# A change to a kernel

A Trainium2 kernel in raw Bass. Each change is traced through the code before it is run; then its result is given, and at the end why.

## The inputs

The reference program's inputs, by name, type and shape:

~~~text
x: float32 [16, 256, 128]
ctx_1024: float32 [16, 64, 128]
L0_xattn_Wq: float32 [128, 128]
L0_xattn_bq: float32 [128]
L0_xattn_Wk: float32 [128, 128]
L0_xattn_bk: float32 [128]
L0_xattn_Wv: float32 [128, 128]
L0_xattn_bv: float32 [128]
L0_xattn_Wo: float32 [128, 128]
L0_xattn_bo: float32 [128]
L0_ffn_Wr: float32 [128, 8]
L0_ffn_br: float32 [8]
L0_ffn_W1: float32 [8, 128, 512]
L0_ffn_b1: float32 [8, 512]
L0_ffn_W2: float32 [8, 512, 128]
L0_ffn_b2: float32 [8, 128]
~~~

## The kernel

This version passes the check below. Parts that the changes do not touch are left out, as marked.

~~~python
import numpy as np
import concourse.bass as bass
from concourse import mybir
from contextlib import ExitStack
F32 = mybir.dt.float32
F32R = mybir.dt.float32r
U32 = mybir.dt.uint32
ALU = mybir.AluOpType
ACT = mybir.ActivationFunctionType
AX_X = mybir.AxisListType.X
P = 128
HEADS = 16
SLOTS = 4
EPS = 1e-5
_WIDTHS = [("ident", P), ("wq_t", P), ("wk_t", P), ("wr", 8), ("bq_col", 1), ("bk_col", 1), ("head_mask", SLOTS),
           ("half_mask", 2), ("max_rows", 2), ("v_fill", 32), ("wv_t", P), ("wo_t", P),
           ("bv_rep", P), ("bo_row", P), ("br_row", 8)]
COL = {}
_at = 0
for _name, _w in _WIDTHS:
    COL[_name] = (_at, _at + _w)
    _at += _w
CONST_W = _at
FIRST_W = COL["wv_t"][0]
def xattn_moe_kernel(nc, x, ctx_t, consts, experts, out):
    B, TOK, D = x.shape
    KEYS = ctx_t.shape[2]
    QT = TOK // P
    HD = D // HEADS
    FC = 4
    F = FC * P
    NE = experts.shape[0]
    HALF = P // 2
    GROUPS = 4
    PAIRS = HEADS // 2
    SCALE = 1.0 / float(np.sqrt(np.float32(HD)))
    assert D == P and QT == 2 and 2 * KEYS == P and HD == 8 and SLOTS == 4 and B == 16
    with ExitStack() as ctx:
        def sb(name, shape, dt=F32):
            return ctx.enter_context(nc.sbuf_tensor(name, shape, dt))
        def psum(name):
            return ctx.enter_context(nc.psum_tensor(name, [P, 2, TOK], F32))
        def sem(name):
            return ctx.enter_context(nc.semaphore(name))
        QB = 3
        cst = sb("cst", [P, CONST_W])
        ctx_sb = sb("ctx_sb", [P, B, KEYS])
        x_sb = sb("x_sb", [P, B, QT, D])
        minus_half = sb("minus_half", [P, QT])
        minus_one = sb("minus_one", [P, QT])
        eps_sb = sb("eps_sb", [P, QT])
        zeros = sb("zeros", [P, TOK])
        table_in = sb("table_in", [P, QT])
        stats1 = sb("stats1", [P, 2, QT, 6])
        mv1 = sb("mv1", [P, B, QT, 2])
        rstd1 = sb("rstd1", [P, B, QT, 1])
        ve1 = sb("ve1", [P, B, QT, 1])
        nm1 = sb("nm1", [P, B, QT, 1])
        shift1 = sb("shift1", [P, B, QT, 1])
        stats2 = sb("stats2", [P, 2, QT, 6])
        mv2 = sb("mv2", [P, 2, QT, 2])
        rstd2 = sb("rstd2", [P, 2, QT, 1])
        ve2 = sb("ve2", [P, 2, QT, 1])
        xn1 = sb("xn1", [P, B, QT, D])
        xn1_t = sb("xn1_t", [P, TOK])
        q_parts = sb("q_parts", [P, 2, 2, TOK], F32R)
        q_stack = sb("q_stack", [P, QB, SLOTS, TOK], F32R)
        k_parts = sb("k_parts", [P, 2, B * KEYS], F32R)
        k_stack = sb("k_stack", [P, SLOTS, B * KEYS])
        k_all = sb("k_all", [P, SLOTS, B * KEYS], F32R)
# ... lines 71 to 90 left out
        EW = F + FC + F + D
# ... lines 92 to 94 left out
        bank_a, bank_b, bank_c, bank_d, bank_e, bank_f, bank_g, bank_q = [psum(f"bank_{k}") for k in "abcdefgq"]
        MAX_BANK = [bank_a, bank_b, bank_c, bank_d]
        SCORE_BANK = [bank_e, bank_f, bank_a, bank_b]
        UP_BANK = [bank_c, bank_d]
        def const(name):
            a, b = COL[name]
            return cst[:, a:b]
        def const_col(name, k):
            a = COL[name][0] + k
            return cst[:, a:a + 1]
        def b1_of(par, c):
            return ew[:, par, F + c:F + c + 1]
        def w2_of(par, c):
            return ew[:, par, F + FC + c * D:F + FC + (c + 1) * D]
        def b2_of(par):
            return ew[:, par, F + FC + F:EW]
        def flat(bank):
            return bank.rearrange("p a t -> p (a t)")
        XLOADS = [0, 1, 2, 4, 10, B]
        PIECE = 4
        CLOADS = [0, 4, 8, B]
        STATS_AT = {-3: (0,), -2: (1,), 0: (2, 3), 1: (4, 5), 2: (6, 7), **{t: (t + 5,) for t in range(3, B - 5)}}
        SCALE_AT = {-3: ((0, 1),), -2: ((1, 2),), 0: ((2, 3),), 1: ((3, 4),), 2: ((4, 6),), 3: ((6, 8),),
                    **{t: ((t + 4, t + 5),) for t in range(4, B - 4)}}
        XN_AT = {1: (3,), 2: (4,), 3: (5,), 4: (6, 7), **{t: (t + 3,) for t in range(5, B - 3)}}
        LATE = 1
        ENDING = 2
        V_AT = {1: 1, 2: 2, 3: 3}
        FILLERS = {1: 2, 2: 1, 3: 1, 4: 2}
        RAMP = 5
        def late(n):
            return n < LATE
        def ending(n):
            return n >= ENDING
        ON_DVE = 2
        x_in = [sem(f"x_in{k}") for k in range(len(XLOADS) - 1)]
        cst_in = [sem(f"cst_in{k}") for k in range(2)]
        ctx_in = [sem(f"ctx_in{k}") for k in range(len(CLOADS) - 1)]
        kstack_in = [sem(f"kstack_in{k}") for k in range(3)]
        qstack_in = [sem(f"qstack_in{k}") for k in range(QB)]
        max_in = [sem(f"max_in{k}") for k in range(QB)]
        up_in = [sem(f"up_in{k}") for k in range(2)]
        down_in = [sem(f"down_in{k}") for k in range(2)]
# ... lines 138 to 146 left out
        bo_done = sem("bo_done")
# ... lines 148 to 163 left out
        xn1t_done = sem("xn1t_done")
        qhi_done = sem("qhi_done")
# ... lines 166 to 174 left out
        q_proj = sem("q_proj")
        smax_done = sem("smax_done")
# ... lines 177 to 192 left out
        rstd1_done = sem("rstd1_done")
# ... lines 194 to 199 left out
        STEPS = range(-3, B + 6)
        def maxt_bank(n):
            return bank_d if n < RAMP else bank_f
        def live(n):
            return 0 <= n < B
        KGROUPS = [(0, PIECE), (PIECE, 2 * PIECE), (2 * PIECE, B)]
        def k_bank(g):
            return flat(bank_f) if g == 2 else bank_g[:, 1, :]
        def k_cols(g):
            return slice(KGROUPS[g][0] * KEYS, KGROUPS[g][1] * KEYS)
        def v_bank(c):
            return bank_g[:, c // 3, :]
        def cols_of(c):
            return slice(c * PIECE * KEYS, (c + 1) * PIECE * KEYS)
        block = ctx.enter_context(nc.Block())
        @block.sync
        def _(sp):
            def load_x(k):
                a, b = XLOADS[k], XLOADS[k + 1]
                sp.dma_start(x_sb[:, a:b], x[a:b].rearrange("b (p q) d -> p b q d", q=QT)).then_inc(x_in[k], 16)
            load_x(0)
            sp.dma_start(ctx_sb[:, 0:CLOADS[1]], ctx_t[0:CLOADS[1]].rearrange("b p k -> p b k")).then_inc(ctx_in[0], 16)
            load_x(1)
            load_x(2)
            def stack_k(g):
                cols = k_cols(g)
                if g == 0:
                    sp.wait_ge(kzero_dve, 1)
                else:
                    sp.wait_ge(kzero_pool, 1)
                sp.wait_ge(khi_done, g + 1)
                for row in range(2):
                    sp.dma_start(k_stack[row::4, :, cols], k_parts[:, 0, cols].bitcast(F32)
                                 ).then_inc(kstack_in[g], 16)
                sp.wait_ge(klo_done, g + 1)
                sp.dma_start(k_stack[2::4, :, cols], k_parts[:, 1, cols].bitcast(F32)).then_inc(kstack_in[g], 16)
# ... lines 236 to 247 left out
            def stack_q_low(n):
                buf = n % QB
                sp.wait_ge(qlo_done, n + 1)
                sp.dma_start(q_stack[1::4, buf].bitcast(F32), q_parts[:, n % 2, 1, :].bitcast(F32)
                             ).then_inc(qstack_in[buf], 16)
            def stack_max(n):
                buf = n % QB
                sp.wait_ge(maxt_done, n + 1)
                if n >= QB:
                    sp.wait_ge(s_done, GROUPS * (n - QB + 1))
                sp.dma_start(q_stack[3::32, buf].bitcast(F32), negmax_t[:, n % 2, :].bitcast(F32)
                             ).then_inc(max_in[buf], 16)
            def split_heads(n):
                sp.wait_ge(heads_out, n + 1)
                if n >= 2:
                    sp.wait_ge(inv_done, n - 1)
                sp.dma_start(denom[:, n % 2], heads_sb[1::2]).then_inc(denom_in, 16)
                if n >= 2:
                    sp.wait_ge(attn_done, n - 1)
                sp.dma_start(numer[:, n % 2], heads_sb[0::2]).then_inc(numer_in, 16)
            def load_expert(n):
                par = n % 2
                sp.wait_ge(id_done, n + 1)
                if n >= 2:
                    sp.wait_ge(down_done, n - 1)
                    sp.wait_ge(x1b2_done, n - 1)
                e = sp.value_load(expert_id[0:1, par, 0:1], min_val=0, max_val=NE - 1)
                for a, b, landed in ((0, F + FC, up_in), (F + FC, EW, down_in)):
                    sp.dma_start(ew[:, par, a:b], experts[bass.ds(e, 1), :, a:b].rearrange("o p c -> p (o c)")
                                 ).then_inc(landed[par], 16)
            def store_y(n):
                par = n % 2
                sp.wait_ge(y_done, n + 1)
                sp.dma_start(out[n:n + 1].rearrange("b (p q) d -> p (b q d)", q=QT),
                             y_sb[:, par].rearrange("p q d -> p (q d)")).then_inc(y_out[par], 16)
            for t in STEPS:
# ... lines 284 to 297 left out
                if live(t - 4) and late(t - 4):
                    load_expert(t - 4)
                if t == -2:
                    stack_k(0)
                if t == -1:
                    load_x(3)
                if t == 2:
                    load_x(4)
                if t == 0:
                    stack_k(1)
                if t == 1:
                    stack_k(2)
            for par in range(2):
                sp.wait_ge(y_out[par], 16 * (B // 2))
        @block.gpsimd
        def _(pool):
            nc.gpsimd.memset(zeros[:], 0.0).then_inc(zeros_set, 1)
            nc.gpsimd.memset(minus_half[:], -0.5).then_inc(half_set, 1)
            nc.gpsimd.memset(eps_sb[:], EPS).then_inc(half_set, 1)
            nc.gpsimd.memset(minus_one[:], -1.0).then_inc(half_set, 1)
            nc.gpsimd.memset(k_stack[:, :, 4 * KEYS:], 0.0).then_inc(kzero_pool, 1)
            def zero_q():
                nc.gpsimd.memset(q_stack[:, 2].bitcast(F32), 0.0).then_inc(qzero_pool, 1)
            def scale1(a, b):
                group = slice(a, b)
                def like(c):
                    return c[:].unsqueeze(1).unsqueeze(3).to_broadcast([P, b - a, QT, 1])
                pool.wait_ge(st1_done, b)
                nc.gpsimd.tensor_tensor(ve1[:, group], mv1[:, group, :, 1:2], like(eps_sb), ALU.add
                                        ).then_inc(ve1_done, b - a)
                pool.wait_ge(ve1_done, b)
                nc.gpsimd.tensor_tensor(rstd1[:, group], ve1[:, group], like(minus_half), ALU.pow
                                        ).then_inc(rstd1_done, b - a)
                if a >= ON_DVE:
                    nc.gpsimd.tensor_tensor(nm1[:, group], mv1[:, group, :, 0:1], like(minus_one), ALU.mult
                                            ).then_inc(nm1_done, b - a)
                    pool.wait_ge(nm1_done, b - ON_DVE)
                    pool.wait_ge(rstd1_done, b)
                    nc.gpsimd.tensor_tensor(shift1[:, group], nm1[:, group], rstd1[:, group], ALU.mult
                                            ).then_inc(shift1_done, b - a)
            def norm2(n):
                par = n % 2
                pool.wait_ge(st2_done, n + 1)
                nc.gpsimd.tensor_tensor(ve2[:, par], mv2[:, par, :, 1:2], eps_sb[:].unsqueeze(2), ALU.add
                                        ).then_inc(ve2_done, 1)
                pool.wait_ge(ve2_done, n + 1)
                nc.gpsimd.tensor_tensor(rstd2[:, par], ve2[:, par], minus_half[:].unsqueeze(2), ALU.pow
                                        ).then_inc(rstd2_done, 1)
                pool.wait_ge(rstd2_done, n + 1)
                if n >= 2:
                    pool.wait_ge(tr2_done, n - 1)
                for q in range(QT):
                    nc.gpsimd.tensor_scalar(xn2[:, par, q, :], x1[:, n % 3, q, :], mv2[:, par, q, 0:1],
                                            rstd2[:, par, q, :], ALU.subtract, ALU.mult).then_inc(xn2_done, 1)
            def diag_k(c, h):
                some = slice(PIECE * c, PIECE * (c + 1))
                pool.wait_ge(kstack_in[min(c, 2)], 16 * 3)
                nc.gpsimd.tensor_scalar(k_diag[:, :, some, h, :],
                                        k_stack[:, :, cols_of(c)].rearrange("p s (b k) -> p s b k", k=KEYS),
                                        const_col("half_mask", h), const_col("max_rows", h), ALU.mult, ALU.add
                                        ).then_inc(kdiag_done, 1)
            def fill_v(c):
                mine = v_all[:, PIECE * c:PIECE * (c + 1)].rearrange("p b c r k -> p (b c) (r k)")
                nc.gpsimd.tensor_copy(mine, const("v_fill").unsqueeze(1).to_broadcast([P, PIECE * PAIRS, 32])
                                      ).then_inc(vfill_done, 1)
            def add_bo(n):
                if n == 0:
                    pool.wait_ge(bo_done, 1)
                if n >= 2:
                    pool.wait_ge(x1_done, n - 1)
                nc.gpsimd.tensor_tensor(x_bo[:, n % 2], x_sb[:, n],
                                        bo_all[:].unsqueeze(1).to_broadcast([P, QT, D]), ALU.add
                                        ).then_inc(xbo_done, 1)
            def normalise_heads(n):
                pool.wait_ge(inv_done, n + 1)
                pool.wait_ge(numer_in, 16 * (n + 1))
                if n >= 1:
                    pool.wait_ge(o_proj, n)
                nc.gpsimd.tensor_tensor(attn_t[:], numer[:, n % 2], inv_sum[:], ALU.mult).then_inc(attn_done, 1)
            def add_b2(n):
                par = n % 2
                pool.wait_ge(down_in[par], 16 * (n // 2 + 1))
                if n >= 1:
                    pool.wait_ge(y_done, n)
                nc.gpsimd.tensor_tensor(x1_b2[:], x1[:, n % 3], b2_of(par).unsqueeze(1).to_broadcast([P, QT, D]),
                                        ALU.add).then_inc(x1b2_done, 1)
            pool.wait_ge(half_set, 3)
            for t in STEPS:
                if t == 0:
                    pool.wait_ge(xn1_dve, 2 * QT)
                    zero_q()
                    fill_v(0)
# ... lines 390 to 396 left out
                if live(t - 3):
                    normalise_heads(t - 3)
                if live(t - 5) and t > RAMP:
                    add_b2(t - 5)
                for a, b in SCALE_AT.get(t, ()):
                    scale1(a, b)
                if live(t - 2):
                    add_bo(t - 2)
                if live(t - 3):
                    norm2(t - 3)
                if live(t - 5) and t <= RAMP:
                    add_b2(t - 5)
                if t == 1:
# ... lines 410 to 414 left out
        def _(act):
            act.dma_start(cst[:, 0:FIRST_W], consts[:, 0:FIRST_W]).then_inc(cst_in[0], 16)
            act.dma_start(cst[:, FIRST_W:], consts[:, FIRST_W:]).then_inc(cst_in[1], 16)
            for k in (1, 2):
                some = slice(CLOADS[k], CLOADS[k + 1])
                act.dma_start(ctx_sb[:, some], ctx_t[some].rearrange("b p k -> p b k")).then_inc(ctx_in[k], 16)
            act.wait_ge(half_set, 1)
            nc.scalar.activation(table_in[:], minus_half[:], ACT.Exp)
            def high_k(g):
                act.wait_ge(k_proj, g + 1)
                nc.scalar.activation(k_parts[:, 0, k_cols(g)], k_bank(g), ACT.Identity, bias=const("bk_col")
                                     ).then_inc(khi_done, 1)
            def place_k(c, slots):
                act.wait_ge(khi_done, min(c, 2) + 1)
                for m in slots:
                    nc.scalar.activation(k_all[:, m, cols_of(c)], k_parts[:, 0, cols_of(c)].bitcast(F32), ACT.Copy,
                                         scale=const_col("head_mask", m)).then_inc(kall_act, 1)
            def v_of(c):
                act.wait_ge(v_proj, c + 1)
                act.wait_ge(vfill_done, c + 1)
                for h in range(2):
                    rows = slice(HALF * h, HALF * (h + 1))
                    mine = v_all[rows, PIECE * c:PIECE * (c + 1)].rearrange("p b c r k -> p (b c) r k")
                    nc.scalar.copy(mine[:, :, HD * h:HD * (h + 1), 0],
                                   v_bank(c)[rows].rearrange("p (c d) -> p c d", d=HD)).then_inc(v_act, 1)
            def normalise_x(n):
                act.wait_ge(shift1_done, n + 1 - ON_DVE)
                for q in range(QT):
                    nc.scalar.activation(xn1[:, n, q, :], x_sb[:, n, q, :], ACT.Identity, bias=shift1[:, n, q, :],
                                         scale=rstd1[:, n, q, :]).then_inc(xn1_act, 1)
            def high_q(n):
                par = n % 2
                act.wait_ge(q_proj, n + 1)
                if n >= 2:
                    act.wait_ge(qstack_in[(n - 2) % QB], 48 * ((n - 2) // QB + 1))
                    act.wait_ge(smax_done, n - 1)
                nc.scalar.activation(q_parts[:, par, 0, :], bank_q[:, 1, :], ACT.Identity,
                                     bias=const("bq_col")).then_inc(qhi_done, 1)
            def exp_group(n, g):
                act.wait_ge(s_done, GROUPS * n + g + 1)
                if g == 0 and n >= 1:
                    act.wait_ge(pv_done, n)
                nc.scalar.activation(probs_t[:, 2 * g:2 * g + 2, :], SCORE_BANK[g][:], ACT.Exp,
                                     scale=SCALE).then_inc(exp_done, 1)
            def copy_heads(n):
                act.wait_ge(pv_done, n + 1)
                if n >= 1:
                    act.wait_ge(numer_in, 16 * n)
                    act.wait_ge(denom_in, 16 * n)
                nc.scalar.copy(heads_sb[:], bank_g[:]).then_inc(heads_out, 1)
            def xn2_transposed(n):
                par = n % 2
                act.wait_ge(tr2_done, n + 1)
                if n >= 2:
                    act.wait_ge(up_done, 2 * (n - 1))
                    act.wait_ge(logit_done, n - 1)
                nc.scalar.activation(xn2_t[:, par, :], bank_f[:, 0, :], ACT.Identity,
                                     accum_out=tok_sum[:, par:par + 1]).then_inc(xn2t_done, 1)
            def max_transposed(n):
                par = n % 2
                act.wait_ge(tmax_done, n + 1)
                if n >= 2:
                    act.wait_ge(max_in[(n - 2) % QB], 16 * ((n - 2) // QB + 1))
                nc.scalar.copy(negmax_t[:, par, :], maxt_bank(n)[0:HEADS, 0, :]).then_inc(maxt_done, 1)
            def xn1_transposed(n):
                act.wait_ge(tr1_done, n + 1)
                if n >= 1:
                    act.wait_ge(q_proj, n)
                nc.scalar.copy(xn1_t[:], bank_e[:, 0, :]).then_inc(xn1t_done, 1)
            def relu(n, half):
                par = n % 2
                if half == 0:
                    act.wait_ge(up_in[par], 16 * (n // 2 + 1))
                    if n >= 1:
                        act.wait_ge(down_done, n)
                for c in (2 * half, 2 * half + 1):
                    act.wait_ge(up_done, 2 * n + half + 1)
                    nc.scalar.activation(hid_t[:, c, :], UP_BANK[half][:, c % 2, :], ACT.Relu,
                                         bias=b1_of(par, c)).then_inc(hid_done, 1)
            for t in STEPS:
# ... lines 495 to 498 left out
                    xn2_transposed(t - 4)
                if live(t - 2):
                    copy_heads(t - 2)
                if live(t + 1) and t < RAMP:
                    xn1_transposed(t + 1)
                    high_q(t + 1)
                if t == 0:
                    high_k(1)
                if live(t - 4) and late(t - 4):
                    xn2_transposed(t - 4)
                if live(t - 1):
                    exp_group(t - 1, 0)
                    exp_group(t - 1, 1)
# ... lines 512 to 526 left out
                    relu(t - 5, 0)
                    if live(t):
                        max_transposed(t)
                    relu(t - 5, 1)
                for n in XN_AT.get(t, ()):
                    normalise_x(n)
                if live(t + 2) and t >= RAMP - 1:
                    xn1_transposed(t + 2)
                if t in (5, 6):
                    place_k(2, (2 * t - 10, 2 * t - 9))
                if t in (7, 8):
                    place_k(3, (2 * t - 14, 2 * t - 13))
                if live(t - 3) and ending(t - 3):
                    xn2_transposed(t - 3)
        @block.tensor
        def _(pe):
            ident = const("ident")
            def keep_busy(bank, times):
                for _ in range(times):
                    nc.tensor.matmul(bank[:, 1, :], zeros[:, 0:P], zeros[:], start=True, stop=True)
            pe.wait_ge(zeros_set, 1)
            keep_busy(bank_f, 4)
            pe.wait_ge(cst_in[0], 16)
            def project_k(g):
                pe.wait_ge(ctx_in[g], 16)
                if g == 1:
                    pe.wait_ge(klo_done, 1)
                if g == 2:
                    pe.wait_ge(bo_done, 1)
                nc.tensor.matmul(k_bank(g), const("wk_t"), ctx_sb[:, KGROUPS[g][0]:KGROUPS[g][1]],
                                 start=True, stop=True).then_inc(k_proj, 1)
            def project_v(c):
                if c == 0:
                    pe.wait_ge(cst_in[1], 16)
                    pe.wait_ge(klo_done, 2)
                if c == 1:
                    pe.wait_ge(klo_done, 2)
                    pe.wait_ge(v_act, 2)
                if c >= 2:
                    pe.wait_ge(heads_out, c - 1)
                if c == 3:
                    pe.wait_ge(x1_done, 1)
                for k in range(PIECE):
                    for h in range(2):
                        mm = nc.tensor.matmul(v_bank(c)[HALF * h:HALF * (h + 1), k * HALF:(k + 1) * HALF],
                                              ctx_sb[:, PIECE * c + k, :], const("wv_t")[:, HALF * h:HALF * (h + 1)],
                                              start=True, stop=True, tile_position=(0, HALF * h))
                mm.then_inc(v_proj, 1)
            def project_bv():
                pe.wait_ge(cst_in[1], 16)
                nc.tensor.matmul(bank_f[:, 0, 0:P], const("bv_rep"), const("wo_t"), start=True, stop=True
                                 ).then_inc(bv_proj, 1)
            def scores_for_max(n):
                par = n % 2
                pe.wait_ge(qhi_done, n + 1)
                pe.wait_ge(kall_dve, 1)
                pe.wait_ge(kall_act, 4 * (n // PIECE) + 1)
                if n >= 1:
                    pe.wait_ge(max_done, 4 * n)
                if 1 <= n <= RAMP:
                    pe.wait_ge(maxt_done, n)
                if n >= 2:
                    pe.wait_ge(exp_done, GROUPS * (n - 1))
                if n >= 6:
                    pe.wait_ge(hid_done, 4 * (n - 5))
                for q in range(QT):
                    for tile in range(4):
                        rows = slice(32 * tile, 32 * (tile + 1))
                        mm = nc.tensor.matmul(MAX_BANK[tile][:, q, :], q_parts[rows, par, 0, q * P:(q + 1) * P],
                                              k_all[rows, :, n * KEYS:(n + 1) * KEYS], start=True, stop=True,
                                              tile_position=(32 * tile, 0))
                mm.then_inc(smax_done, 1)
# ... lines 599 to 616 left out
            def logits(n):
# ... lines 618 to 625 left out
                nc.tensor.matmul(bank_q[0:1, 0, 0:NE], tok_sum[:, par:par + 1], const("wr"),
                                 start=True, stop=True).then_inc(logit_done, 1)
            def scores_t(n):
                buf = n % QB
                pe.wait_ge(qstack_in[buf], 48 * (n // QB + 1))
                pe.wait_ge(max_in[buf], 16 * (n // QB + 1))
                if n < 3 * PIECE:
                    pe.wait_ge(kdiag_done, 2 * (n // PIECE + 1))
                else:
                    pe.wait_ge(kdiag_done, 8)
                if n == 0:
                    pe.wait_ge(klo_done, 3)
                pe.wait_ge(xn1t_done, min(n + 3, B))
                for shalf in range(2):
                    if shalf == 0 and n >= 3:
                        pe.wait_ge(xn2t_done, n - 2)
                    if shalf == 1 and live(n + 1):
                        pe.wait_ge(max_done, 4 * (n + 1) + 2)
                    for low in range(2):
# ... lines 645 to 652 left out
            def project_o(n):
                pe.wait_ge(attn_done, n + 1)
                if live(n + 1):
                    pe.wait_ge(heads_out, n + 2)
                elif live(n - 3):
                    pe.wait_ge(y_done, n - 2)
                for q in range(QT):
                    mm = nc.tensor.matmul(bank_g[:, 0, q * P:(q + 1) * P], attn_t[:, q * P:(q + 1) * P],
                                          const("wo_t"), start=True, stop=True)
                mm.then_inc(o_proj, 1)
            def project_q(n):
                pe.wait_ge(xn1t_done, n + 1)
                if n >= 1:
                    pe.wait_ge(qlo_done, n)
                if n <= RAMP:
                    if live(n - 6):
                        pe.wait_ge(route_done, n - 5)
                elif live(n - 5):
                    pe.wait_ge(route_done, n - 4)
                nc.tensor.matmul(bank_q[:, 1, :], const("wq_t"), xn1_t[:], start=True, stop=True
                                 ).then_inc(q_proj, 1)
            def transpose_max(n):
                par = n % 2
                pe.wait_ge(max_done, 4 * (n + 1))
                if n >= RAMP:
                    pe.wait_ge(exp_done, GROUPS * (n - 1) + 2)
                for q in range(QT):
                    mm = nc.tensor.transpose(maxt_bank(n)[0:HEADS, 0, q * P:(q + 1) * P], negmax[:, par, q, :], ident)
                mm.then_inc(tmax_done, 1)
            def up(n, half):
                par = n % 2
                if half == 0:
                    pe.wait_ge(up_in[par], 16 * (n // 2 + 1))
                if live(n + 5):
                    pe.wait_ge(max_done, 4 * (n + 5) + 3 + half)
                elif n >= 1:
                    pe.wait_ge(hid_done, 4 * (n - 1) + 2 * half + 2)
                for c in (2 * half, 2 * half + 1):
                    mm = nc.tensor.matmul(UP_BANK[half][:, c % 2, :], ew[:, par, c * P:(c + 1) * P],
                                          xn2_t[:, par, :], start=True, stop=True)
                mm.then_inc(up_done, 1)
            def transpose1(n):
                if n < ON_DVE:
                    pe.wait_ge(xn1_dve, QT * (n + 1))
                else:
                    pe.wait_ge(xn1_act, QT * (n + 1 - ON_DVE))
                if live(n - 3):
                    pe.wait_ge(exp_done, GROUPS * (n - 3) + 1)
                if n >= 1:
                    pe.wait_ge(xn1t_done, n)
                for q in range(QT):
                    mm = nc.tensor.transpose(bank_e[:, 0, q * P:(q + 1) * P], xn1[:, n, q, :], ident)
                mm.then_inc(tr1_done, 1)
            def down(n, half):
                par = n % 2
                if half == 0:
                    pe.wait_ge(down_in[par], 16 * (n // 2 + 1))
                    if live(n + 2):
                        pe.wait_ge(x1_done, n + 3)
                    elif n >= 1:
                        pe.wait_ge(y_done, n)
                pe.wait_ge(hid_done, 4 * n + 2 * half + 2)
                for c in (2 * half, 2 * half + 1):
                    for q in range(QT):
                        mm = nc.tensor.matmul(bank_g[:, 0, q * P:(q + 1) * P], hid_t[:, c, q * P:(q + 1) * P],
                                              w2_of(par, c), start=(c == 0 and q == 0), stop=(c == FC - 1),
                                              skip_group_check=True)
                if half == 1:
                    mm.then_inc(down_done, 1)
# ... lines 722 to 733 left out
            for t in STEPS:
# ... lines 735 to 744 left out
                    keep_busy(bank_e, 1)
                if live(t + 1) and t < RAMP:
                    transpose1(t + 1)
                    if 2 <= t < RAMP - 1:
                        keep_busy(bank_f, 1)
                    project_q(t + 1)
                if t == -1:
                    project_bv()
                if t == 0:
                    project_k(1)
                if t == 3:
                    project_o(0)
                if live(t - 4) and late(t - 4):
# ... lines 758 to 778 left out
                    project_q(t + 1)
                if live(t - 5):
                    up(t - 5, 0)
                    if live(t):
                        transpose_max(t)
                    up(t - 5, 1)
                if live(t + 2) and t >= RAMP - 1:
                    transpose1(t + 2)
                if live(t - 5):
                    down(t - 5, 0)
                    down(t - 5, 1)
                if live(t - 3) and ending(t - 3):
                    transpose2(t - 3)
        @block.vector
        def _(dve):
            nc.vector.memset(k_stack[:, :, 0:4 * KEYS], 0.0).then_inc(kzero_dve, 1)
            nc.vector.memset(q_stack[:, 0].bitcast(F32), 0.0).then_inc(qzero_done, 1)
            def low_k(g):
                dve.wait_ge(khi_done, g + 1)
                nc.vector.scalar_tensor_tensor(
                    out=k_parts[:, 1, k_cols(g)], in0=k_bank(g), scalar=const("bk_col"),
                    in1=k_parts[:, 0, k_cols(g)].bitcast(F32), op0=ALU.add, op1=ALU.subtract).then_inc(klo_done, 1)
            def place_k():
                dve.wait_ge(khi_done, 1)
                for m in range(3):
                    st = nc.vector.tensor_scalar(k_all[:, m, cols_of(0)], k_parts[:, 0, cols_of(0)].bitcast(F32),
                                                 const_col("head_mask", m), None, ALU.mult)
                st.then_inc(kall_dve, 1)
            def add_bias_rows():
                dve.wait_ge(bv_proj, 1)
                nc.vector.tensor_tensor(bo_all[:], bank_f[:, 0, 0:P], const("bo_row"), ALU.add).then_inc(bo_done, 1)
            def normalise_x(n):
                dve.wait_ge(rstd1_done, n + 1)
                for q in range(QT):
                    nc.vector.tensor_scalar(xn1[:, n, q, :], x_sb[:, n, q, :], mv1[:, n, q, 0:1],
                                            rstd1[:, n, q, :], ALU.subtract, ALU.mult).then_inc(xn1_dve, 1)
            def add_y(n):
                par = n % 2
                dve.wait_ge(down_done, n + 1)
                dve.wait_ge(x1b2_done, n + 1)
                if n >= 2:
                    dve.wait_ge(y_out[par], 16 * (n // 2))
                nc.vector.tensor_tensor(y_sb[:, par], bank_g[:, 0, :].rearrange("p (q d) -> p q d", q=QT),
                                        x1_b2[:], ALU.add).then_inc(y_done, 1)
            def reduce_max(n, tiles):
                par = n % 2
                if tiles[0] == 0:
                    dve.wait_ge(smax_done, n + 1)
                    if n >= 2:
                        dve.wait_ge(tmax_done, n - 1)
                for tile in tiles:
                    nc.vector.tensor_reduce(negmax[:, par, :, SLOTS * tile:SLOTS * (tile + 1)],
                                            MAX_BANK[tile][:].rearrange("p q (s k) -> p q s k", k=KEYS),
                                            AX_X, ALU.max, negate=True).then_inc(max_done, 1)
            def route_logits(n):
                dve.wait_ge(logit_done, n + 1)
                if n >= 1:
                    dve.wait_ge(id_done, n)
                nc.vector.scalar_tensor_tensor(out=route[:], in0=bank_q[0:1, 0, 0:NE], scalar=1.0 / TOK,
                                               in1=const("br_row")[0:1], op0=ALU.mult, op1=ALU.add
                                               ).then_inc(route_done, 1)
            def route_best(n):
                dve.wait_ge(route_done, n + 1)
                nc.vector.max(route_top[:], route[:]).then_inc(top_done, 1)
                dve.wait_ge(top_done, n + 1)
                if n >= 2:
                    dve.wait_ge(up_in[n % 2], 16 * (n // 2))
                nc.vector.max_index(expert_id[:, n % 2, :], route_top[:], route[:]).then_inc(id_done, 1)
            def add_x1(n):
                par = n % 2
                dve.wait_ge(o_proj, n + 1)
                dve.wait_ge(xbo_done, n + 1)
                if n >= 3:
                    dve.wait_ge(x1b2_done, n - 2)
                nc.vector.tensor_tensor(x1[:, n % 3], bank_g[:, 0, :].rearrange("p (q d) -> p q d", q=QT),
                                        x_bo[:, par], ALU.add).then_inc(x1_done, 1)
            def stats2_of(n):
                par = n % 2
                dve.wait_ge(x1_done, n + 1)
                for q in range(QT):
                    st = nc.vector.bn_stats(stats2[:, par, q, :], x1[:, n % 3, q, :])
                st.then_inc(st2_raw, 1)
                dve.wait_ge(st2_raw, n + 1)
                if n >= 2:
                    dve.wait_ge(xn2_done, QT * (n - 1))
                for q in range(QT):
                    st = nc.vector.bn_aggr(mv2[:, par, q, :], stats2[:, par, q, :])
                st.then_inc(st2_done, 1)
            def stats1_of(n):
                par = n % 2
                for k, first in enumerate(XLOADS[:-1]):
                    if n == first:
                        dve.wait_ge(x_in[k], 16)
                for q in range(QT):
                    st = nc.vector.bn_stats(stats1[:, par, q, :], x_sb[:, n, q, :])
                st.then_inc(st1_raw, 1)
                dve.wait_ge(st1_raw, n + 1)
                for q in range(QT):
                    st = nc.vector.bn_aggr(mv1[:, n, q, :], stats1[:, par, q, :])
                st.then_inc(st1_done, 1)
            def low_q(n):
                par = n % 2
                dve.wait_ge(qhi_done, n + 1)
                if n >= 2:
                    dve.wait_ge(qstack_in[(n - 2) % QB], 48 * ((n - 2) // QB + 1))
                nc.vector.scalar_tensor_tensor(
                    out=q_parts[:, par, 1, :], in0=bank_q[:, 1, :], scalar=const("bq_col"),
                    in1=q_parts[:, par, 0, :].bitcast(F32), op0=ALU.add, op1=ALU.subtract
                ).then_inc(qlo_done, 1)
            def invert_sums(n):
                dve.wait_ge(denom_in, 16 * (n + 1))
                if n >= 1:
                    dve.wait_ge(attn_done, n)
                nc.vector.reciprocal(inv_sum[:], denom[:, n % 2]).then_inc(inv_done, 1)
            for t in STEPS:
                if t == -2:
                    normalise_x(0)
                    dve.wait_ge(cst_in[0], 16)
                    place_k()
                if t == -1:
# ... lines 899 to 914 left out
                if t == 0:
                    low_k(1)
                    nc.vector.memset(q_stack[:, 1].bitcast(F32), 0.0).then_inc(qzero_done, 1)
                if live(t - 3):
                    add_x1(t - 3)
                    stats2_of(t - 3)
                if live(t - 4) and late(t - 4):
                    route_logits(t - 4)
                    route_best(t - 4)
                if live(t + 1) and t >= RAMP:
                    low_q(t + 1)
                for n in STATS_AT.get(t, ()):
                    stats1_of(n)
                if t == -1:
                    low_q(0)
                    dve.wait_ge(cst_in[1], 16)
                    add_bias_rows()
                if live(t - 2):
                    invert_sums(t - 2)
_ARGS = ["x", "ctx_t", "consts", "experts"]
def kernel(**inputs):
    import concourse.bacc as _bacc
    from concourse.bass_utils import run_bass_kernel_spmd as _run
    a = {k: np.asarray(v) for k, v in inputs.items()}
    x, ctx = a["x"], a["ctx_1024"]
    B, TOK, D = x.shape
    KEYS = ctx.shape[1]
    W1, W2 = a["L0_ffn_W1"], a["L0_ffn_W2"]
    NE, _, F = W1.shape
    HD = D // HEADS
    f32 = np.float32
    feature = np.arange(D).reshape(2, 2, SLOTS, HD)
    rows_of = feature.transpose(0, 1, 3, 2).reshape(D)
    by_slot = feature.reshape(2, 2, 2, 2, HD)
    value_order = by_slot.transpose(1, 2, 0, 3, 4).reshape(D)
    out_order = by_slot.transpose(0, 3, 1, 4, 2).reshape(D)
    parts = {name: np.zeros((P, b - a_), f32) for name, (a_, b) in COL.items()}
    parts["ident"][:] = np.eye(P, dtype=f32)
    parts["wq_t"][:] = a["L0_xattn_Wq"].T[:, rows_of]
    parts["wk_t"][:] = a["L0_xattn_Wk"].T[:, rows_of]
    parts["wv_t"][:] = a["L0_xattn_Wv"].T[:, value_order]
    parts["wo_t"][:] = a["L0_xattn_Wo"].T[out_order]
    parts["bo_row"][:] = a["L0_xattn_bo"][None]
    parts["wr"][:] = a["L0_ffn_Wr"]
    parts["br_row"][:] = a["L0_ffn_br"][None]
    parts["bq_col"][:, 0] = a["L0_xattn_bq"][rows_of]
    parts["bk_col"][:, 0] = a["L0_xattn_bk"][rows_of]
    row = np.arange(P)
    h_of, s_of = (row // 32) % 2, row % SLOTS
    parts["head_mask"][:] = s_of[:, None] == np.arange(SLOTS)[None]
    parts["half_mask"][:] = h_of[:, None] == np.arange(2)[None]
    parts["max_rows"][:] = (h_of[:, None] == np.arange(2)[None]) & ((row % 32) == 3)[:, None]
    by_key = (row // KEYS)[:, None] == (np.arange(2 * HD) // HD)[None]
    parts["v_fill"][:, 1::2] = by_key
    parts["bv_rep"][:] = a["L0_xattn_bv"][out_order][:, None]
    consts = np.concatenate([parts[name] for name in COL], axis=1)
    experts = np.concatenate([
        W1,
        a["L0_ffn_b1"].reshape(NE, F // P, P).transpose(0, 2, 1),
        W2.reshape(NE, F // P, P, D).transpose(0, 2, 1, 3).reshape(NE, P, F // P * D),
        np.broadcast_to(a["L0_ffn_b2"][:, None, :], (NE, P, D)),
    ], axis=2)
    arrays = {"x": x, "ctx_t": ctx.transpose(0, 2, 1), "consts": consts, "experts": experts}
    nc = _bacc.Bacc("TRN2", target_bir_lowering=False, num_devices=1)
    in_map, args = {}, []
    for name in _ARGS:
        v = np.ascontiguousarray(arrays[name])
        in_map[f"in_{name}"] = v
        args.append(nc.dram_tensor(f"in_{name}", v.shape, mybir.dt.from_np(v.dtype), kind="ExternalInput").ap())
    args.append(nc.dram_tensor("out_y", x.shape, F32, kind="ExternalOutput").ap())
    xattn_moe_kernel(nc, *args)
    r = _run(nc, [in_map], core_ids=[0])
    return r.results[0]["out_y"]
~~~

## The check

Each version is built for the chip and then run in the instruction-level simulator with its race detector on. The run must end, and the outputs must be finite and agree with the reference within bounds. A version can fail by a data race, a semaphore race, a deadlock, NaN or inf, wrong values, a read of memory that it has not written, or a refusal by the build. The simulator fills memory that was never written with NaN and refuses most reads of bytes that still belong to an earlier tile.

## Change 1, to the kernel above

~~~diff
--- before.py
+++ after.py
@@ -13,7 +13,7 @@
 SLOTS = 4
 EPS = 1e-5
 _WIDTHS = [("ident", P), ("wq_t", P), ("wk_t", P), ("wr", 8), ("bq_col", 1), ("bk_col", 1), ("head_mask", SLOTS),
-           ("half_mask", 2), ("max_rows", 2), ("v_fill", 32), ("wv_t", P), ("wo_t", P),
+           ("half_mask", 2), ("max_rows", 2), ("v_fill", 32), ("centre", P), ("wv_t", P), ("wo_t", P),
            ("bv_rep", P), ("bo_row", P), ("br_row", 8)]
 COL = {}
 _at = 0
@@ -22,7 +22,7 @@
     _at += _w
 CONST_W = _at
 FIRST_W = COL["wv_t"][0]
-def xattn_moe_kernel(nc, x, ctx_t, consts, experts, out):
+def xattn_moe_kernel(nc, x, x_t, ctx_t, consts, experts, out):
     B, TOK, D = x.shape
     KEYS = ctx_t.shape[2]
     QT = TOK // P
@@ -43,6 +43,7 @@
         def sem(name):
             return ctx.enter_context(nc.semaphore(name))
         QB = 3
+        OLD = 6
         cst = sb("cst", [P, CONST_W])
         ctx_sb = sb("ctx_sb", [P, B, KEYS])
         x_sb = sb("x_sb", [P, B, QT, D])
@@ -55,13 +56,17 @@
         mv1 = sb("mv1", [P, B, QT, 2])
         rstd1 = sb("rstd1", [P, B, QT, 1])
         ve1 = sb("ve1", [P, B, QT, 1])
-        nm1 = sb("nm1", [P, B, QT, 1])
-        shift1 = sb("shift1", [P, B, QT, 1])
+        nm1 = sb("nm1", [P, OLD, QT, 1])
+        shift1 = sb("shift1", [P, OLD, QT, 1])
         stats2 = sb("stats2", [P, 2, QT, 6])
         mv2 = sb("mv2", [P, 2, QT, 2])
         rstd2 = sb("rstd2", [P, 2, QT, 1])
         ve2 = sb("ve2", [P, 2, QT, 1])
-        xn1 = sb("xn1", [P, B, QT, D])
+        xn1 = sb("xn1", [P, OLD, QT, D])
+        xt_sb = sb("xt_sb", [P, B - OLD, TOK])
+        rstd_rows = sb("rstd_rows", [2 * B, 2, P])
+        scale_bc = sb("scale_bc", [P, B - OLD, TOK])
+        wq_c = sb("wq_c", [P, P])
         xn1_t = sb("xn1_t", [P, TOK])
         q_parts = sb("q_parts", [P, 2, 2, TOK], F32R)
         q_stack = sb("q_stack", [P, QB, SLOTS, TOK], F32R)
@@ -111,12 +116,15 @@
         def flat(bank):
             return bank.rearrange("p a t -> p (a t)")
         XLOADS = [0, 1, 2, 4, 10, B]
+        XTLOADS = [OLD, 10, B]
+        ROWS_AT = {3: (6, 8), 5: (8, 10), 7: (10, 12), 9: (12, 14), 11: (14, 16)}
+        XS_AT = {t: t + 2 for t in range(OLD - 2, B - 2)}
         PIECE = 4
         CLOADS = [0, 4, 8, B]
         STATS_AT = {-3: (0,), -2: (1,), 0: (2, 3), 1: (4, 5), 2: (6, 7), **{t: (t + 5,) for t in range(3, B - 5)}}
         SCALE_AT = {-3: ((0, 1),), -2: ((1, 2),), 0: ((2, 3),), 1: ((3, 4),), 2: ((4, 6),), 3: ((6, 8),),
-                    **{t: ((t + 4, t + 5),) for t in range(4, B - 4)}}
-        XN_AT = {1: (3,), 2: (4,), 3: (5,), 4: (6, 7), **{t: (t + 3,) for t in range(5, B - 3)}}
+                    **{t: ((t + 3, t + 5),) for t in range(5, B - 4, 2)}}
+        XN_AT = {1: (3,), 2: (4,), 3: (5,)}
         LATE = 1
         ENDING = 2
         V_AT = {1: 1, 2: 2, 3: 3}
@@ -128,6 +136,13 @@
             return n >= ENDING
         ON_DVE = 2
         x_in = [sem(f"x_in{k}") for k in range(len(XLOADS) - 1)]
+        xt_in = [sem(f"xt_in{k}") for k in range(len(XTLOADS) - 1)]
+        rows_out = sem("rows_out")
+        scale_in = [sem(f"scale_in{k}") for k in range(2)]
+        rows_done = sem("rows_done")
+        wqc_done = sem("wqc_done")
+        xs_done = sem("xs_done")
+        rstd_set = sem("rstd_set")
         cst_in = [sem(f"cst_in{k}") for k in range(2)]
         ctx_in = [sem(f"ctx_in{k}") for k in range(len(CLOADS) - 1)]
         kstack_in = [sem(f"kstack_in{k}") for k in range(3)]
@@ -211,12 +226,24 @@
             return bank_g[:, c // 3, :]
         def cols_of(c):
             return slice(c * PIECE * KEYS, (c + 1) * PIECE * KEYS)
+        scratch = nc.dram_tensor("scratch", (B, TOK), F32, kind="Internal").ap()
         block = ctx.enter_context(nc.Block())
         @block.sync
         def _(sp):
             def load_x(k):
                 a, b = XLOADS[k], XLOADS[k + 1]
                 sp.dma_start(x_sb[:, a:b], x[a:b].rearrange("b (p q) d -> p b q d", q=QT)).then_inc(x_in[k], 16)
+            def load_xt(k):
+                a, b = XTLOADS[k], XTLOADS[k + 1]
+                sp.dma_start(xt_sb[:, a - OLD:b - OLD], x_t[a:b].rearrange("b p t -> p b t")).then_inc(xt_in[k], 16)
+            def spread_scale(k, a, b):
+                sp.wait_ge(rows_done, k + 1)
+                sp.dma_start(scratch[a:b].rearrange("b (q t) -> (b q) t", q=QT), rstd_rows[2 * a:2 * b, k % 2, :]
+                             ).then_inc(rows_out, 16)
+                sp.wait_ge(rows_out, 16 * (k + 1))
+                sp.dma_start(scale_bc[:, a - OLD:b - OLD].rearrange("p b t -> p (b t)"),
+                             scratch[a:b].rearrange("b t -> (b t)").unsqueeze(0).to_broadcast([P, (b - a) * TOK])
+                             ).then_inc(scale_in[k % 2], 16)
             load_x(0)
             sp.dma_start(ctx_sb[:, 0:CLOADS[1]], ctx_t[0:CLOADS[1]].rearrange("b p k -> p b k")).then_inc(ctx_in[0], 16)
             load_x(1)
@@ -301,8 +328,14 @@
                     stack_k(0)
                 if t == -1:
                     load_x(3)
+                if t == 1:
+                    load_xt(0)
                 if t == 2:
                     load_x(4)
+                if t == 4:
+                    load_xt(1)
+                if t in ROWS_AT:
+                    spread_scale((t - 3) // 2, *ROWS_AT[t])
                 if t == 0:
                     stack_k(1)
                 if t == 1:
@@ -315,6 +348,7 @@
             nc.gpsimd.memset(minus_half[:], -0.5).then_inc(half_set, 1)
             nc.gpsimd.memset(eps_sb[:], EPS).then_inc(half_set, 1)
             nc.gpsimd.memset(minus_one[:], -1.0).then_inc(half_set, 1)
+            nc.gpsimd.memset(rstd1[:], 0.0).then_inc(rstd_set, 1)
             nc.gpsimd.memset(k_stack[:, :, 4 * KEYS:], 0.0).then_inc(kzero_pool, 1)
             def zero_q():
                 nc.gpsimd.memset(q_stack[:, 2].bitcast(F32), 0.0).then_inc(qzero_pool, 1)
@@ -326,9 +360,11 @@
                 nc.gpsimd.tensor_tensor(ve1[:, group], mv1[:, group, :, 1:2], like(eps_sb), ALU.add
                                         ).then_inc(ve1_done, b - a)
                 pool.wait_ge(ve1_done, b)
+                if a == 0:
+                    pool.wait_ge(rstd_set, 1)
                 nc.gpsimd.tensor_tensor(rstd1[:, group], ve1[:, group], like(minus_half), ALU.pow
                                         ).then_inc(rstd1_done, b - a)
-                if a >= ON_DVE:
+                if ON_DVE <= a < OLD:
                     nc.gpsimd.tensor_tensor(nm1[:, group], mv1[:, group, :, 0:1], like(minus_one), ALU.mult
                                             ).then_inc(nm1_done, b - a)
                     pool.wait_ge(nm1_done, b - ON_DVE)
@@ -360,6 +396,12 @@
                 mine = v_all[:, PIECE * c:PIECE * (c + 1)].rearrange("p b c r k -> p (b c) (r k)")
                 nc.gpsimd.tensor_copy(mine, const("v_fill").unsqueeze(1).to_broadcast([P, PIECE * PAIRS, 32])
                                       ).then_inc(vfill_done, 1)
+            def scale_x(n):
+                k = (n - OLD) // 2
+                pool.wait_ge(scale_in[k % 2], 16 * (k // 2 + 1))
+                pool.wait_ge(xt_in[0 if n < XTLOADS[1] else 1], 16)
+                nc.gpsimd.tensor_tensor(xt_sb[:, n - OLD], xt_sb[:, n - OLD], scale_bc[:, n - OLD], ALU.mult
+                                        ).then_inc(xs_done, 1)
             def add_bo(n):
                 if n == 0:
                     pool.wait_ge(bo_done, 1)
@@ -400,6 +442,8 @@
                     add_b2(t - 5)
                 for a, b in SCALE_AT.get(t, ()):
                     scale1(a, b)
+                if t in XS_AT:
+                    scale_x(XS_AT[t])
                 if live(t - 2):
                     add_bo(t - 2)
                 if live(t - 3):
@@ -530,8 +574,6 @@
                     relu(t - 5, 1)
                 for n in XN_AT.get(t, ()):
                     normalise_x(n)
-                if live(t + 2) and t >= RAMP - 1:
-                    xn1_transposed(t + 2)
                 if t in (5, 6):
                     place_k(2, (2 * t - 10, 2 * t - 9))
                 if t in (7, 8):
@@ -552,7 +594,7 @@
                 if g == 1:
                     pe.wait_ge(klo_done, 1)
                 if g == 2:
-                    pe.wait_ge(bo_done, 1)
+                    pe.wait_ge(wqc_done, 1)
                 nc.tensor.matmul(k_bank(g), const("wk_t"), ctx_sb[:, KGROUPS[g][0]:KGROUPS[g][1]],
                                  start=True, stop=True).then_inc(k_proj, 1)
             def project_v(c):
@@ -574,7 +616,8 @@
                 mm.then_inc(v_proj, 1)
             def project_bv():
                 pe.wait_ge(cst_in[1], 16)
-                nc.tensor.matmul(bank_f[:, 0, 0:P], const("bv_rep"), const("wo_t"), start=True, stop=True
+                nc.tensor.matmul(bank_f[:, 0, 0:P], const("bv_rep"), const("wo_t"), start=True, stop=True)
+                nc.tensor.matmul(bank_f[:, 1, 0:P], const("centre"), const("wq_t"), start=True, stop=True
                                  ).then_inc(bv_proj, 1)
             def scores_for_max(n):
                 par = n % 2
@@ -635,7 +678,7 @@
                     pe.wait_ge(kdiag_done, 8)
                 if n == 0:
                     pe.wait_ge(klo_done, 3)
-                pe.wait_ge(xn1t_done, min(n + 3, B))
+                pe.wait_ge(xn1t_done, min(n + 2, OLD))
                 for shalf in range(2):
                     if shalf == 0 and n >= 3:
                         pe.wait_ge(xn2t_done, n - 2)
@@ -661,7 +704,11 @@
                                           const("wo_t"), start=True, stop=True)
                 mm.then_inc(o_proj, 1)
             def project_q(n):
-                pe.wait_ge(xn1t_done, n + 1)
+                if n < OLD:
+                    pe.wait_ge(xn1t_done, n + 1)
+                else:
+                    pe.wait_ge(xs_done, n + 1 - OLD)
+                    pe.wait_ge(wqc_done, 1)
                 if n >= 1:
                     pe.wait_ge(qlo_done, n)
                 if n <= RAMP:
@@ -669,8 +716,8 @@
                         pe.wait_ge(route_done, n - 5)
                 elif live(n - 5):
                     pe.wait_ge(route_done, n - 4)
-                nc.tensor.matmul(bank_q[:, 1, :], const("wq_t"), xn1_t[:], start=True, stop=True
-                                 ).then_inc(q_proj, 1)
+                weights, tokens = (const("wq_t"), xn1_t[:]) if n < OLD else (wq_c[:], xt_sb[:, n - OLD])
+                nc.tensor.matmul(bank_q[:, 1, :], weights, tokens, start=True, stop=True).then_inc(q_proj, 1)
             def transpose_max(n):
                 par = n % 2
                 pe.wait_ge(max_done, 4 * (n + 1))
@@ -782,8 +829,6 @@
                     if live(t):
                         transpose_max(t)
                     up(t - 5, 1)
-                if live(t + 2) and t >= RAMP - 1:
-                    transpose1(t + 2)
                 if live(t - 5):
                     down(t - 5, 0)
                     down(t - 5, 1)
@@ -807,6 +852,7 @@
             def add_bias_rows():
                 dve.wait_ge(bv_proj, 1)
                 nc.vector.tensor_tensor(bo_all[:], bank_f[:, 0, 0:P], const("bo_row"), ALU.add).then_inc(bo_done, 1)
+                nc.vector.tensor_copy(wq_c[:], bank_f[:, 1, 0:P]).then_inc(wqc_done, 1)
             def normalise_x(n):
                 dve.wait_ge(rstd1_done, n + 1)
                 for q in range(QT):
@@ -876,6 +922,14 @@
                 for q in range(QT):
                     st = nc.vector.bn_aggr(mv1[:, n, q, :], stats1[:, par, q, :])
                 st.then_inc(st1_done, 1)
+            def scale_rows(k, a, b):
+                dve.wait_ge(rstd1_done, b)
+                if k >= 2:
+                    dve.wait_ge(rows_out, 16 * (k - 1))
+                for g in range(P // 32):
+                    rows = slice(32 * g, 32 * (g + 1))
+                    tr = nc.vector.transpose(rstd_rows[:, k % 2, rows], rstd1[rows].rearrange("p b q o -> p (b q o)"))
+                tr.then_inc(rows_done, 1)
             def low_q(n):
                 par = n % 2
                 dve.wait_ge(qhi_done, n + 1)
@@ -925,13 +979,15 @@
                     low_q(t + 1)
                 for n in STATS_AT.get(t, ()):
                     stats1_of(n)
+                if t in ROWS_AT:
+                    scale_rows((t - 3) // 2, *ROWS_AT[t])
                 if t == -1:
                     low_q(0)
                     dve.wait_ge(cst_in[1], 16)
                     add_bias_rows()
                 if live(t - 2):
                     invert_sums(t - 2)
-_ARGS = ["x", "ctx_t", "consts", "experts"]
+_ARGS = ["x", "x_t", "ctx_t", "consts", "experts"]
 def kernel(**inputs):
     import concourse.bacc as _bacc
     from concourse.bass_utils import run_bass_kernel_spmd as _run
@@ -955,6 +1011,7 @@
     parts["wv_t"][:] = a["L0_xattn_Wv"].T[:, value_order]
     parts["wo_t"][:] = a["L0_xattn_Wo"].T[out_order]
     parts["bo_row"][:] = a["L0_xattn_bo"][None]
+    parts["centre"][:] = np.eye(P, dtype=f32) - f32(1.0 / D)
     parts["wr"][:] = a["L0_ffn_Wr"]
     parts["br_row"][:] = a["L0_ffn_br"][None]
     parts["bq_col"][:, 0] = a["L0_xattn_bq"][rows_of]
@@ -974,7 +1031,7 @@
         W2.reshape(NE, F // P, P, D).transpose(0, 2, 1, 3).reshape(NE, P, F // P * D),
         np.broadcast_to(a["L0_ffn_b2"][:, None, :], (NE, P, D)),
     ], axis=2)
-    arrays = {"x": x, "ctx_t": ctx.transpose(0, 2, 1), "consts": consts, "experts": experts}
+    arrays = {"x": x, "x_t": x.reshape(B, P, TOK // P, D).transpose(0, 3, 2, 1).reshape(B, D, TOK), "ctx_t": ctx.transpose(0, 2, 1), "consts": consts, "experts": experts}
     nc = _bacc.Bacc("TRN2", target_bir_lowering=False, num_devices=1)
     in_map, args = {}, []
     for name in _ARGS:
~~~

### Trace

1. Hunks in order.
- `_WIDTHS` gains `centre` (128 columns), placed before `wv_t`, so `FIRST_W` grows.
- The signature gains `x_t`, and `OLD = 6` is added.
- `nm1`, `shift1` and `xn1` shrink to 6 items. New SBUF buffers are `xt_sb`, `rstd_rows` [32, 2, 128], `scale_bc` and `wq_c`.
- New tables are `XTLOADS`, `ROWS_AT` and `XS_AT`; `SCALE_AT` and `XN_AT` are edited. Nine semaphores and a DRAM `scratch` are added.
- SP gains `load_xt` and `spread_scale`.
- Pool gains a memset of `rstd1`, the `rstd_set` wait, a bound on the shift part, and `scale_x`.
- ACT loses `xn1_transposed(t + 2)`.
- PE: `project_k(2)` waits `wqc_done`; `project_bv` adds a matmul into `bank_f[:, 1]`; the `scores_t` wait weakens; `project_q` has two forms; `transpose1(t + 2)` goes.
- DVE gains the `wq_c` copy and `scale_rows`.
- The host adds `centre` and `x_t`.

2. Constants. `centre` lies below `FIRST_W`, so it arrives with `cst_in[0]`, which PE waits for at its start. The matmul gives centre.T @ wq_t. As `centre` is symmetric, `wq_c` = (I - 1/D) wq_t. Then `wq_c.T @ (x * rstd)` equals wq_t.T applied to (x - mean) * rstd, because rstd is constant over the features of one token. The algebra holds in fp32.

3. Token order. The old column of `xn1_t` is q*128+p for token 2p+q. The host's `x_t` reshapes to (B, P, 2, D) and transposes to (B, D, q, p), giving the same columns. `rstd1` flattens to column 2b+q, and each 32x32 transpose puts it at row 2b+q, columns 32g..32g+31. For k=0 the DMA takes rows 12:16 to `scratch[6:8]` as (b q) t. Each item's 256 values are ordered (q, p), which matches.

4. Shrunk buffers. In the printed lines `transpose1(t + 1)` and `xn1_transposed(t + 1)` run for t < 5, so n = 0..5. ACT `normalise_x` is printed for 3, 4, 5. The shift groups are (2,3), (3,4), (4,6), as (6,8) fails `a < OLD`. `shift1_done` reaches 4, and n=5 waits for 4. Every index stays below 6.

5. `SCALE_AT` now gives (8,10) at t=5, (10,12) at 7, (12,14) at 9 and (14,16) at 11. Stats 9 is at t=4, 11 at 6, 13 at 8 and 15 at 10, so each `st1_done` wait is fed in an earlier step.

6. Does the transpose read `rstd1` while Pool writes it? `scale_rows(0)` on DVE at t=3 reads all 32 columns. Columns 16..31 hold the memset, ordered by `rstd_set` before the first pow and then `rstd1_done` >= 8. Pool writes (8,10) only after `st1_done` >= 10. That count comes from `stats1_of(9)` at t=4, behind the transposes on the strict-FIFO DVE queue, and its `bn_aggr` also waits on a semaphore raised after them. For (10,12) the gate is stats 11 at t=6, after the t=5 transposes; for (14,16) it is stats 15 at t=10, after the t=9 ones. No overlap remains.

7. Reuse of `rstd_rows[:, k % 2]`: k=2 waits `rows_out` >= 16, k=4 waits >= 48. SP waits `rows_out` to 16*(k+1) before its next spread, so no two transfers mix on that semaphore. The same wait orders the `scratch` write before its read, which the Trainium skill's DMA page requires, since a queue alone does not order dependent DMAs.

8. `scale_in`: k=0,2,4 share semaphore 0, with waits 16, 32, 48. Could k=2 be in flight with k=0? Spread 2 needs `rows_done` 3, hence `rstd1_done` 12, hence Pool at step 7, which had already passed `scale_x(6)` and its wait on 16 at step 4. k=3 needs Pool step 9, past `scale_x(8)` at step 6. k=4 needs step 11, past `scale_x(10)` at step 8. No ambiguity.

9. `scale_x`: steps 4..13 give n = 6..15. `xt_in[0]` covers 6..9 and `xt_in[1]` covers 10..15, matching `XTLOADS`. The product is in place, one slot per item, both inputs and the output in SBUF, legal for Pool. PE waits `xs_done` n-5.

10. Cycle? For n=8: Pool step 6 waits for SP step 5, which waits for DVE step 5, which waits for Pool's `scale1(8,10)` in step 5, printed before `scale_x(7)`. `scale_x(7)` itself uses k=0. At t=7 Pool runs `normalise_heads(4)` and `add_b2(2)` before `scale1`. The latter needs `y_done` 2; in the DVE loop `add_y` can only sit in left-out lines ahead of `scale_rows`. DVE `low_q(6)` at step 5 needs `project_q(6)`, which needs `scale_x(6)` from Pool step 4. Every printed dependency points to an earlier step or an earlier position. The rest of SP's order is left out.

11. `bank_f` at the start: `project_bv` writes both halves, each with `start=True` and no accumulation, and `bv_proj` is raised by the second matmul. DVE adds, then copies. `project_k(2)` waits `wqc_done`. `scores_t(0)` writes bank_f after `klo_done` 3, itself behind `project_k(2)`. The printed `keep_busy(bank_f, 1)` runs at t = 2 and 3, later. So the longer DVE read is covered.

12. Weakened wait: `min(n + 3, B)` becomes `min(n + 2, OLD)`. It protects bank_e, where ACT reads the transpose. `transpose1(n)`'s wait on item n-3's exp puts `scores_t(t-1)` behind `transpose1(t+1)` in step t. For n=1 at step 2, `transpose1(3)` fills bank_e and needs `xn1t_done` 4, while the new wait asks only 3. Does that race? `project_q(3)` follows `transpose1(3)` on PE and waits `xn1t_done` >= 4. For n=3, `project_q(5)` waits 6; from n=4 on the new wait is itself 6. The gap is closed by `project_q`.

13. Removed `transpose1(t + 2)` carried `exp_done` for bank_e. `scores_t(n)` waits for max items of n+1, so `scores_for_max(n + 1)` is earlier, with `exp_done` >= 4n: all exps through n-1 are complete before bank_e is rewritten. For n=15 no `transpose1` ever gave that guard, since the last covered item 12. `bank_f` keeps its `xn2t_done` wait. Parts of `scores_t` and `transpose2` are left out.

14. `bank_q` for n >= 6: the `qlo_done` and `route_done` waits are unchanged. `xn1_t` is no longer overwritten after item 5.

15. Space. Growth is 20480 - 10240 + 512 + 1024 + 512 - 160 = 12128 bytes. Sizes implied by use (including `k_diag` 32768, `v_all` 16384, `ew` 9248, `probs_t` 8192) give about 207300 in total against about 212800. It fits by over 5 KiB, though some declarations are left out.

16. Forecast: a pass. The riskiest new access is the whole-tile read of `rstd1` by the DVE transpose beside Pool's writes, closed by `pool.wait_ge(st1_done, b)` together with the DVE order. Residual risk is the space estimate and the hidden SP and PE order.

Verdict before the run: it passes the check (chance of passing: 82 in 100).

### Result

The version passed the check.

## Why change 1 passed

A near version failed with a data race:

~~~text
PsumBankConflict: PSUM bank conflict (core 0): Activation READ(bank_q) and the earlier PE WRITE(bank_q) both use PSUM bank 7, partitions 0-31, and nothing orders them: the earlier instruction is PE instruction #49 and engine Activation is only synchronized with PE instructions through #48.
Prior Instruction I-1767 :  PE Matmult out=[dt.float32@bank_q_set:[[512, 128], [1, 128]]] in=[dt.float32@cst_set+128:[[1082, 128], [1, 128]], dt.float32@cst_set+434:[[1082, 128], [1, 128]]] start_tensor_calc=True stop_tensor_calc=True tile_size=(128, 128) tile_position=(0, 0)  update:S[wqc_proj]++1
[cut]
~~~

From that version to this one:

~~~diff
--- before.py
+++ after.py
@@ -141,5 +141,4 @@
         scale_in = [sem(f"scale_in{k}") for k in range(2)]
         rows_done = sem("rows_done")
-        wqc_proj = sem("wqc_proj")
         wqc_done = sem("wqc_done")
         xs_done = sem("xs_done")
@@ -548,7 +547,4 @@
                     xn1_transposed(t + 1)
                     high_q(t + 1)
-                if t == 1:
-                    act.wait_ge(wqc_proj, 1)
-                    nc.scalar.copy(wq_c[:], bank_q[:, 0, 0:P]).then_inc(wqc_done, 1)
                 if t == 0:
                     high_k(1)
@@ -599,5 +595,5 @@
                     pe.wait_ge(klo_done, 1)
                 if g == 2:
-                    pe.wait_ge(bo_done, 1)
+                    pe.wait_ge(wqc_done, 1)
                 nc.tensor.matmul(k_bank(g), const("wk_t"), ctx_sb[:, KGROUPS[g][0]:KGROUPS[g][1]],
                                  start=True, stop=True).then_inc(k_proj, 1)
@@ -621,5 +617,6 @@
             def project_bv():
                 pe.wait_ge(cst_in[1], 16)
-                nc.tensor.matmul(bank_f[:, 0, 0:P], const("bv_rep"), const("wo_t"), start=True, stop=True
+                nc.tensor.matmul(bank_f[:, 0, 0:P], const("bv_rep"), const("wo_t"), start=True, stop=True)
+                nc.tensor.matmul(bank_f[:, 1, 0:P], const("centre"), const("wq_t"), start=True, stop=True
                                  ).then_inc(bv_proj, 1)
             def scores_for_max(n):
@@ -799,7 +796,4 @@
                         keep_busy(bank_f, 1)
                     project_q(t + 1)
-                if t == 1:
-                    nc.tensor.matmul(bank_q[:, 0, 0:P], const("centre"), const("wq_t"), start=True, stop=True
-                                     ).then_inc(wqc_proj, 1)
                 if t == -1:
                     project_bv()
@@ -859,4 +853,5 @@
                 dve.wait_ge(bv_proj, 1)
                 nc.vector.tensor_tensor(bo_all[:], bank_f[:, 0, 0:P], const("bo_row"), ALU.add).then_inc(bo_done, 1)
+                nc.vector.tensor_copy(wq_c[:], bank_f[:, 1, 0:P]).then_inc(wqc_done, 1)
             def normalise_x(n):
                 dve.wait_ge(rstd1_done, n + 1)
~~~

The easiest place to break was where the extra product `const("centre")` times `const("wq_t")` lands in PSUM. In the near version it went to `bank_q[:, 0, 0:P]` right after `project_q(t + 1)` at `t == 1`. `bank_q` is [128, 2, 256] fp32, so both halves share one 2 KiB bank. The message shows an Activation READ of `bank_q` synchronised with PE only through #48, while #49, the centre product, writes bank 7. The reader is likely `high_q(2)`: its `q_proj` wait covers the projection, not the matmul behind it.

The passing version writes `bank_f[:, 1, 0:P]` inside `project_bv`, ahead of `.then_inc(bv_proj, 1)`. DVE reads both halves only after `dve.wait_ge(bv_proj, 1)`. The copy raises `wqc_done`, and `pe.wait_ge(wqc_done, 1)` holds `project_k(2)`, which refills `bank_f`. The old `bo_done` wait would have covered only the addition, not the copy behind it. `scores_t(0)` comes later through `klo_done` 3.

The deciding rule, that two engines may not use one bank and quadrant unordered even in disjoint columns, comes from the message and from the PSUM page of the Trainium skill, which calls it a hardware error on trn2. The near kernel's behaviour on a chip is not run.

The trace in hindsight. The forecast was right. Step 11 decided it: it closes both DVE reads of `bank_f` with `wqc_done`, though step 16 ranks the `rstd1` transpose as the riskier access.

Step 12 is false where "item n-3's exp puts `scores_t(t-1)` behind `transpose1(t+1)`": with n = t+1 that wait covers item t-2. The order follows instead from the old wait `min(n + 3, B)`, which would ask for t+2 at item t-1 and would block if that transpose stood behind it.

Step 13 leaves item 15 without a named guard, and steps 12 and 13 lean on the partly left-out `scores_t`. Step 15's total rested on declarations left out; the pass settles that the buffers fit, and the hidden SP and PE order under the simulator.

To carry over. When a change adds a matmul into a free half of a PSUM tile, check every other engine that reads or writes the other half of that 2 KiB bank in the same quadrant: either its wait must cover the new matmul or the new matmul must wait for that access, and the next write of that bank and quadrant by another engine must wait for the last reader.
